# A change to a kernel

A Trainium2 kernel in raw Bass. Each change is traced through the code before it is run; then its result is given, and at the end why.

## The inputs

From the reference program:

~~~python
kernel_name = 'mk_seq_preln_d1_jaxref_r8_99ad74'
_drawn_inputs = setup_inputs
def setup_inputs(seed: int=0):
    np.random.seed(seed)
    _w = jnp.asarray
    def _L0_attn_setup():
        import jax, jax.numpy as jnp
        import numpy as np
        import math
        HIDDEN = 512
        NUM_HEADS = 32
        HEAD_DIM = HIDDEN // NUM_HEADS
        SCALE = 1.0 / HEAD_DIM
        def _alibi_slopes(n_heads: int) -> np.ndarray:
            cp2 = 2 ** math.floor(math.log2(n_heads))
            base = 2 ** (-2 ** (-(math.log2(cp2) - 3)))
            slopes = base ** np.arange(1, cp2 + 1, dtype=np.float32)
            if cp2 != n_heads:
                extra_base = 2 ** (-2 ** (-(math.log2(2 * cp2) - 3)))
                n_rem = min(cp2, n_heads - cp2)
                extra = extra_base ** np.arange(1, 1 + 2 * n_rem, 2, dtype=np.float32)
                slopes = np.concatenate([slopes, extra])
            return slopes.astype(np.float32)
        key = jax.random.key(seed)
        k1, k2, k3, k4, k5 = jax.random.split(key, 5)
        B, S = (2, 256)
        return {'hidden_states': jax.random.normal(k1, (B, S, HIDDEN), dtype=jnp.float32), 'w_attn': jax.random.normal(k2, (HIDDEN, 3 * HIDDEN), dtype=jnp.float32) * 0.02, 'b_attn': jnp.zeros((3 * HIDDEN,), dtype=jnp.float32), 'w_proj': jax.random.normal(k3, (HIDDEN, HIDDEN), dtype=jnp.float32) * 0.02, 'b_proj': jnp.zeros((HIDDEN,), dtype=jnp.float32)}
    _L0_attn_in = _L0_attn_setup()
    def _L0_ffn_setup():
        import jax, jax.numpy as jnp
        import numpy as np
        HIDDEN = 512
        INTER = 1376
        key = jax.random.key(seed)
        k0, k1, k2, k3 = jax.random.split(key, 4)
        scale_h = 1.0 / np.sqrt(HIDDEN)
        scale_i = 1.0 / np.sqrt(INTER)
        return {'x': jax.random.normal(k0, (4, 32, HIDDEN), dtype=jnp.float32), 'w_gate': jax.random.normal(k1, (INTER, HIDDEN), dtype=jnp.float32) * scale_h, 'w_up': jax.random.normal(k2, (INTER, HIDDEN), dtype=jnp.float32) * scale_h, 'w_down': jax.random.normal(k3, (HIDDEN, INTER), dtype=jnp.float32) * scale_i}
    _L0_ffn_in = _L0_ffn_setup()
    _d = {'L0_attn_hidden_states': _L0_attn_in['hidden_states'], 'L0_attn_w_attn': _L0_attn_in['w_attn'], 'L0_attn_b_attn': _L0_attn_in['b_attn'], 'L0_attn_w_proj': _L0_attn_in['w_proj'], 'L0_attn_b_proj': _L0_attn_in['b_proj'], 'L0_ffn_w_gate': _L0_ffn_in['w_gate'], 'L0_ffn_w_up': _L0_ffn_in['w_up'], 'L0_ffn_w_down': _L0_ffn_in['w_down']}
    _x0 = _d['L0_attn_hidden_states']
    _d['L0_attn_hidden_states'] = jax.random.normal(jax.random.fold_in(jax.random.key(seed), 1), (4, 512, 512), dtype=_x0.dtype)
    del _x0
    return _d
def setup_inputs(seed=0):
    import zlib
    import numpy as np
    out = dict(_drawn_inputs(seed))
    spreads = {'L0_attn_b_attn': (0.0, 0.1), 'L0_attn_b_proj': (0.0, 0.1)}
    factors = {}
    for name, (base, spread) in spreads.items():
        noise = np.random.default_rng([zlib.crc32(name.encode()), seed]).standard_normal(out[name].shape)
        drawn = base * np.exp(spread * noise) if base else spread * noise
        out[name] = jnp.asarray(drawn.astype(out[name].dtype))
    for name, factor in factors.items():
        out[name] = (out[name] * factor).astype(out[name].dtype)
    return out
~~~

## The kernel

This version passes the check below. Parts that the changes do not touch are left out, as marked.

~~~python
from contextlib import ExitStack
import numpy as np
import concourse.bass as bass
from concourse import mybir
F32 = mybir.dt.float32
F32R = mybir.dt.float32r
BF16 = mybir.dt.bfloat16
ACT = mybir.ActivationFunctionType
ALU = mybir.AluOpType
AX = mybir.AxisListType
P = 128
B, S, D = 4, 512, 512
H, HD = 32, 16
F = 1376
KT = D // P
TT = S // P
HG = P // HD
G = H // HG
NQ = H // 4
QG = NQ // G
SLOTS = 4
FT = (F + P - 1) // P
EPS = 1e-5
NEG = -1e30
Q_TERM = (0, 1, 2, 0, 1, 0)
K_TERM = (0, 0, 0, 1, 1, 2)
TERMS = len(Q_TERM)
ROW_X = TERMS * HD
K_MAX = ROW_X + 1
K_SUM = ROW_X + 5
FINE = 32
N_FINE = S // FINE - 1
K_EXP = K_SUM + N_FINE
T_TILES, S_TILES = ((0,), (1, 3), (2,)), ((3,), (2,), (0, 1))
WIDE = (512, 512, 256)
COL0 = (0, 512, 1024)
NBLK = sum(WIDE) // P
BM_AT, BM_N = (12, 8, 3), (4, 3, 3)
PT_RING = 6
VH = HD + 1
HEADS, CHUNKS, GROUPS = B * H, B * NQ, B * G
AHEAD = 8
CB = CHUNKS // B
EARLY = 4
MADE = ((("V", 2, 0), ("V", 3, 0)), (("Q", 3, 0), ("K", 3, 0)), (("P", 0, -1), ("P", 1, -1)), (("P", 2, -1), ("P", 3, -1)),
        (("Q", 0, 1), ("K", 0, 1)), (("Q", 1, 1), ("K", 1, 1)), (("V", 0, 1), ("V", 1, 1)), (("Q", 2, 1), ("K", 2, 1)))
MADE_BANK = ((5, 7), (5, 7), (7, 5), (5, 7), (5, 7), (5, 7), (5, 7), (5, 7))
TOKENS_AT = {2: ((0, 5), (1, 5)), 3: ((2, 7), (3, 7))}
def made(c):
    return [(kind, c // CB + off, i) for kind, i, off in MADE[c % CB] if 0 <= c // CB + off < B]
def tile_sequence():
    seq = [(("T", 0, k), (0, 1, 2, 7)[k]) for k in range(KT)]
    seq += [(("Q", 0, 0), 5), (("K", 0, 0), 7), (("V", 0, 0), 3), (("V", 0, 1), 4), (("Q", 0, 1), 5), (("K", 0, 1), 7),
            (("Q", 0, 2), 5), (("K", 0, 2), 7)]
    for c in range(CHUNKS):
        if c // CB + 1 <= B:
            seq += [(("T", c // CB + 1, k), bank) for k, bank in TOKENS_AT.get(c % CB, ())]
        tiles = made(c)
        if tiles:
            seq += list(zip(tiles, MADE_BANK[c % CB]))
    return seq + [(("P", B - 1, t), (0, 1, 2, 7)[t]) for t in range(TT)]
SEQ = tile_sequence()
TILE_AT = {tile: n for n, (tile, _) in enumerate(SEQ)}
BY_ACT = "TQKV"
BY_DVE = "TQKP"
def act_reads(*tile):
    return sum(kind in BY_ACT for (kind, _, _), _ in SEQ[:TILE_AT[tile] + 1])
def dve_reads(*tile):
    return sum(kind in BY_DVE for (kind, _, _), _ in SEQ[:TILE_AT[tile] + 1])
def tiles_done(*tile):
    return TILE_AT[tile] + 1
def before_in_bank(*tile):
    n = TILE_AT[tile]
    earlier = [t for t, bank in SEQ[:n] if bank == SEQ[n][1]]
    return earlier[-1] if earlier else None
def tile_bank(*tile):
    return SEQ[TILE_AT[tile]][1]
def group_made(b, g):
    return [t for t, _ in SEQ if t[0] == "K"].index(("K", b, g))
def slopes():
    start = 2.0 ** (-(2.0 ** -(np.log2(H) - 3)))
    return (start ** np.arange(1, H + 1, dtype=np.float32)).astype(np.float32)
def bf16_part(x):
    return (x.view(np.uint32) & np.uint32(0xFFFF0000)).view(np.float32)
# ... lines 85 to 93 left out
    step = np.arange(1, N_FINE + 1)[:, None]
    later = (of == step).astype(np.float32)
    before = np.where(of < step, np.float32(NEG), np.float32(0.0))
    return np.concatenate(parts), np.concatenate([np.stack([pos, one, pos, one, pos]), later, before])
def rounds(b, per, k=0):
    return (b + 1) * per + k
def wait_apart(eng, apart, semaphore, value):
    eng.wait_ge(semaphore, value)
    eng.sem_inc(apart, 1)
def statistics(dve, src, stats, t):
    return dve.bn_stats(stats[:, t, :], src[:, t, :])
def moments(dve, stats, mv, moments_ready):
    for t in range(TT):
        last = dve.bn_aggr(mv[:, t, :], stats[:, t, :])
    last.then_inc(moments_ready, 1)
def normalise(dve, src, dst, mv, rstd, moments_ready, rstd_ready, count):
    dve.wait_ge(moments_ready, count)
    dve.wait_ge(rstd_ready, count)
    for t in range(TT):
        last = dve.tensor_scalar(dst[:, t, :], src[:, t, :], mv[:, t, 0:1], rstd[:, t:t + 1], ALU.subtract, ALU.mult)
    return last
def inverse_deviation(pool, mv, rstd, minus_half, moments_ready, var_ready, rstd_ready, count):
    pool.wait_ge(moments_ready, count)
    pool.tensor_scalar(mv[:, :, 1], mv[:, :, 1], EPS, None, ALU.add).then_inc(var_ready, 1)
    pool.wait_ge(var_ready, count)
    pool.tensor_tensor(rstd[:, :], mv[:, :, 1], minus_half[:, :], ALU.pow).then_inc(rstd_ready, 1)
def inverse_deviation_apart(pool, apart, mv, rstd, minus_half, moments_ready, var_ready, rstd_ready, count):
    wait_apart(pool, apart, moments_ready, count)
    pool.tensor_scalar(mv[:, :, 1], mv[:, :, 1], EPS, None, ALU.add).then_inc(var_ready, 1)
    pool.wait_ge(var_ready, count)
    pool.tensor_tensor(rstd[:, :], mv[:, :, 1], minus_half[:, :], ALU.pow).then_inc(rstd_ready, 1)
def need(eng, semaphore, value):
    if value > 0:
        eng.wait_ge(semaphore, value)
def kernel_body(nc, x_d, wqkv_d, bqkv_d, wproj_d, bproj_d, wgu_d, wd_d, qx_d, kx_d, out_d):
    with ExitStack() as whole:
        bank = [whole.enter_context(nc.psum_tensor(f"bank{i}", [P, 512], F32)) for i in range(8)]
        ident = whole.enter_context(nc.sbuf_tensor("ident", [P, P], F32))
        minus_half = whole.enter_context(nc.sbuf_tensor("minus_half", [P, TT], F32))
        fT_hi = whole.enter_context(nc.sbuf_tensor("fT_hi", [P, KT, S], F32R))
        fT_lo = whole.enter_context(nc.sbuf_tensor("fT_lo", [P, KT, S], F32R))
        xt = whole.enter_context(nc.sbuf_tensor("xt", [P, TT, D], F32))
        wgu_early = [xt[:, 2 * i:2 * i + 2, :].rearrange("p c (k m) -> p c k m", k=KT) for i in range(2)]
        w_hi = whole.enter_context(nc.sbuf_tensor("w_hi", [P, KT * 3 * D], F32R))
        w_lo = whole.enter_context(nc.sbuf_tensor("w_lo", [P, KT * 3 * D], F32R))
# ... lines 139 to 141 left out
        early_in = [whole.enter_context(nc.semaphore(f"early_in{i}")) for i in range(2)]
        x1_stored = [whole.enter_context(nc.semaphore(f"x1_stored{i}")) for i in range(2)]
        tokens_dram = nc.dram_tensor("tokens_dram", [B, TT, P, D], F32, kind="Internal").ap()
# ... lines 145 to 148 left out
def attention(nc, x_d, wqkv_d, bqkv_d, wproj_d, bproj_d, qx_d, kx_d, tokens_dram, bank, ident, minus_half, fT_hi, fT_lo,
              xt, wgu_d, wgu_early, early_in, x1_stored, w_hi, w_lo, wgu_e_hi, wgu_e_lo, gu_hi, gu_lo):
    x_v = x_d.rearrange("b (t p) d -> b t p d", p=P)
    stack_dram = nc.dram_tensor("stack_dram", [2, GROUPS, TERMS, P, S], BF16, kind="Internal").ap()
    slopes_dram = nc.dram_tensor("slopes_dram", [3, H, S], BF16, kind="Internal").ap()
    k_rows_dram = nc.dram_tensor("k_rows_dram", [K_EXP - ROW_X, S], BF16, kind="Internal").ap()
    q_rows_dram = nc.dram_tensor("q_rows_dram", [N_FINE, S], BF16, kind="Internal").ap()
    inv_dram = nc.dram_tensor("inv_dram", [GROUPS, HG, S], F32, kind="Internal").ap()
    pv_dram = nc.dram_tensor("pv_dram", [GROUPS, QG * P, S], F32, kind="Internal").ap()
    with ExitStack() as ctx:
        def sb(name, shape, dt=F32):
            return ctx.enter_context(nc.sbuf_tensor(name, shape, dt))
        def sem(name):
            return ctx.enter_context(nc.semaphore(name))
        wqkv_hi = w_hi[:, :].rearrange("p (k n) -> p k n", k=KT)
        wqkv_lo = w_lo[:, :].rearrange("p (k n) -> p k n", k=KT)
        wproj_hi = sb("wproj_hi", [P, KT, D], F32R)
        wproj_lo = sb("wproj_lo", [P, KT, D], F32R)
        bias_qkv = sb("bias_qkv", [P, 3 * G])
        bproj = sb("bproj", [P, D])
        identb = sb("identb", [P, P], BF16)
        mask_qk = sb("mask_qk", [P, P], BF16)
        stats = sb("stats", [P, TT, 6])
        mv = sb("mv", [P, TT, 2])
        rstd = sb("rstd", [P, TT])
        aT_hi = sb("aT_hi", [P, G, S], F32R)
        aT_lo = sb("aT_lo", [P, G, S], F32R)
        scratch = sb("scratch", [P, 4 * S])
        part = scratch[:, 0:3 * S].bitcast(BF16).rearrange("p (c a s) -> p c a s", c=2, a=3)
        rest = scratch[:, 3 * S:4 * S]
        wgu_raw = [scratch[:, 2 * S * f:2 * S * (f + 1)].rearrange("p (c k m) -> p c k m", c=2, k=KT) for f in range(2)]
        wgu_raw += wgu_early
        silu = scratch[:, 0:2 * S].rearrange("p (f s) -> p f s", f=2)
        gu = scratch[:, 2 * S:4 * S].rearrange("p (f s) -> p f s", f=2)
        q_st = sb("q_st", [P, SLOTS, 4, S], BF16)
        k_st = sb("k_st", [P, SLOTS, 4, S], BF16)
        pt = sb("pt", [P, PT_RING, NBLK * P])
        v_nat = sb("v_nat", [P, 2, TT, H * VH + 2 * HD - VH])
        bm = sb("bm", [P, 4, TT * TT])
        mx = sb("mx", [P, 4, TT])
        mparts = sb("mparts", [P, 2, 4 * TT], BF16)
        mt = sb("mt", [2 * 4 * TT, 2, P], BF16)
        weighed = sb("weighed", [P, 4, S])
        pv_raw = weighed[:, 0:2, :]
        attnT = weighed[:, 2, :]
        sums = weighed[:, 3, :]
        row_sums = sb("row_sums", [P, HG * S // P])
        xr_ring = sb("xr", [P, 2, D])
        def xr(b, t):
            if b == B - 1 and t >= 2:
                return pt[:, t, 0:D]
            return xr_ring[:, t % 2, :]
# ... lines 201 to 204 left out
        kx_raw = pt_flat[ROW_X:K_EXP, n + S:n + 2 * S]
        qx_sb = q_st[0:3 * H, SLOTS - 1, 0, :]
        kx_sb = q_st[ROW_X:K_EXP, SLOTS - 1, 1, :]
        qm_raw = pt_flat[0:N_FINE, n + 2 * S:n + 3 * S]
        qm_sb = q_st[0:N_FINE, SLOTS - 1, 2, :]
        rows_in = sem("rows_in")
        bias_in = sem("bias_in")
# ... lines 212 to 215 left out
        zeroed = sem("zeroed")
        masks_made = sem("masks_made")
# ... lines 218 to 225 left out
        step_done = sem("step_done")
# ... lines 227 to 237 left out
        s_done = sem("s_done")
        s_maxed = sem("s_maxed")
        m_ready = sem("m_ready")
# ... lines 241 to 266 left out
        GATE_BANK = (3, 5)
        block = ctx.enter_context(nc.Block())
        QU = 3 * 4
        STACK_INCS = 3 * 16
        HALVES = 2
        HS = S // HALVES
        PARTS_INCS = 3 * 16
        LAST = GROUPS - 1
        def sums_of(c):
            return c // 2 - 1 if c % 2 == 0 and c >= 2 else None
        def loaded_at(c):
            at = {1: (-1, 3), 3: (0, 0), 5: (0, 1), 7: (0, 2)}.get(c % CB)
            return group_of(c, at)
        def divided_at(c):
            at = {1: (-1, 3), 4: (0, 0), 6: (0, 1), 7: (0, 2)}.get(c % CB)
            return group_of(c, at)
        def late(c):
            return c % CB in (1, 7)
        def divides(c, i):
            half = i - (2 if late(c) else 1)
            return (divided_at(c), half) if divided_at(c) is not None and half in range(HALVES) else None
        def highs(c, i):
            if i == 0 and late(c - 1) and c > 0 and divided_at(c - 1) is not None:
                return divided_at(c - 1), 1
            half = i - (3 if late(c) else 2)
            return (divided_at(c), half) if c < CHUNKS and divided_at(c) is not None and half in range(HALVES) else None
        def lows(c, i):
            if c > 0 and divided_at(c - 1) is not None and i < 2:
                if late(c - 1):
                    return [(divided_at(c - 1), i)]
                if (c - 1) % CB == 4 and i == 0:
                    return [(divided_at(c - 1), 1)]
            if i == 3 and c < CHUNKS and divided_at(c) is not None and not late(c):
                return [(divided_at(c), half) for half in range(1 if c % CB == 4 else HALVES)]
            return []
        def group_of(c, at):
            if at is None or c // CB + at[0] < 0:
                return None
            return (c // CB + at[0]) * G + at[1]
        def tokens_at(c, i):
            b = c // CB + 1
            if c % CB in TOKENS_AT and i < 2 and b <= B:
                return b, TOKENS_AT[c % CB][i][0]
            return None
        def statistics_at(c):
            if c == 0:
                return 1
            return c // CB + 2 if c % CB == 5 and c // CB + 2 <= B else None
        def normalised_at(c):
            if c == 1:
                return 1
            return c // CB + 1 if c % CB == 0 and c // CB >= 1 else None
        @block.sync
        def _(sp):
# ... lines 321 to 344 left out
            def store_parts(kind, b, g):
                c, n = "QK".index(kind), group_made(b, g)
                q_parts, k_parts = part[:, 0, :, :], part[:, 1, :, :]
                sources = ((q_parts[:, 0:3, :], q_parts[:, 0:2, :], q_parts[:, 0:1, :]),
                           [k_parts[:, i:i + 1, :].broadcast_to([P, m, S]) for i, m in enumerate((3, 2, 1))])
                sp.wait_ge(p3_done, 2 * n + c + 1)
                for r, m, src in zip((0, 3, 5), (3, 2, 1), sources[c]):
                    sp.dma_start(stack_dram[c, b * G + g, r:r + m].rearrange("r p s -> p r s"), src).then_inc(parts_stored[c], 16)
            def load_stacks(c):
                a, at, s = c // QG, c % QG * 4, c % SLOTS
                need(sp, t_done, QU * (c + 1 - SLOTS))
                n = group_made(a // G, a % G)
                for i, st in enumerate((q_st, k_st)):
                    sp.wait_ge(parts_stored[i], (n + 1) * PARTS_INCS)
                    sp.dma_start(st[0:ROW_X, s, :, :], stack_dram[i, a].rearrange("r (e h) s -> (r e) h s", h=HG)
                                 [:, at:at + 4, :]).then_inc(stacked[s], 16)
                h = 4 * c % H
                sp.dma_start(q_st[ROW_X:K_SUM:2, s, :, :], slopes_dram[:, h:h + 4, :]).then_inc(stacked[s], 16)
            def load_tokens(b):
                sp.wait_ge(tile_done, tiles_done("T", b - 1, KT - 1))
                if b == B:
                    for s in x1_stored:
                        sp.wait_ge(s, TT // 2 * 16)
                for t in range(TT):
                    sp.dma_start(xt[:, t, :], x_v[b, t] if b < B else tokens_dram[0, t]).then_inc(x_in[t], 16)
            def store_pv(c):
                sp.wait_ge(pv_copied, c + 1)
                sp.dma_start(pv_dram[c // QG, c % QG * P:(c % QG + 1) * P, :], pv_raw[:, c % 2, :]).then_inc(pv_stored[c % 2], 16)
            def load_row_sums(a):
                for i in range(2):
                    sp.wait_ge(pv_stored[i], (a + 1) * 16)
                sp.dma_start(row_sums[:, :], pv_dram[a].rearrange("(h e) (a s) -> h e a s", e=2 * HD, a=P // HG)
                             [:, HD, :, :]).then_inc(row_sums_in, 16)
            def store_inverses(a):
                sp.wait_ge(inverted, a + 1)
                sp.dma_start(inv_dram[a].rearrange("h (a s) -> h a s", a=P // HG), row_sums[:, :]).then_inc(inv_stored, 16)
            def load_group(a):
                rows = pv_dram[a].rearrange("(h e) s -> h e s", e=2 * HD)
                if a < LAST:
                    sp.wait_ge(inv_stored, (a + 1) * 16)
                    sums_src = inv_dram[a].rearrange("h (o s) -> h o s", o=1).broadcast_to([HG, HD, S])
                else:
                    for i in range(2):
                        sp.wait_ge(pv_stored[i], (a + 1) * 16)
                    sums_src = rows[:, HD:HD + 1, :].broadcast_to([HG, HD, S])
                need(sp, attn_split, a * HALVES)
                sp.dma_start(sums[:, :], sums_src).then_inc(attn_in, 16)
                sp.dma_start(attnT[:, :], rows[:, 0:HD, :]).then_inc(attn_in, 16)
            def load_residual(b, t):
                need(sp, x1_stored[t % 2], 16 * (2 * b + t // 2) if b < B - 1 or t < 2 else 0)
                if b == B - 1 and t >= 2:
                    sp.wait_ge(pv_done, CHUNKS - 1)
                    sp.wait_ge(xr_biased, b * TT + t - 1)
                sp.dma_start(xr(b, t), x_v[b, t]).then_inc(xr_in[t % 2], 16)
            def store_tokens(b, t):
                sp.wait_ge(dve_read, dve_reads("P", b, t))
                sp.dma_start(tokens_dram[b, t], xr(b, t)).then_inc(x1_stored[t % 2], 16)
# ... lines 402 to 463 left out
                if c == CHUNKS - 1:
                    load_residual(B - 1, 2)
                    load_residual(B - 1, 3)
            store_pv(CHUNKS - 1)
            load_group(LAST)
            for t in range(TT):
                store_tokens(B - 1, t)
        @block.gpsimd
        def _(pool):
            for m in (ident, identb, mask_qk):
                pool.memset(m[:, :], 0.0).then_inc(zeroed, 1)
            pool.memset(minus_half[:, :], -0.5).then_inc(zeroed, 1)
            pool.memset(bm[:, :, :], NEG).then_inc(zeroed, 1)
            pool.memset(v_nat[:, :, :, :], 1.0).then_inc(zeroed, 1)
            pool.wait_ge(zeroed, 6)
            for m in (ident, identb):
                pool.affine_select(out=m[:, :], in_=m[:, :], compare_op=ALU.not_equal, fill=1.0, base=0,
                                   pattern=[[-1, P]], channel_multiplier=1).then_inc(masks_made, 1)
            pool.affine_select(out=mask_qk[:, :], in_=mask_qk[:, :], compare_op=ALU.is_ge, fill=NEG, base=0,
                               pattern=[[-1, P]], channel_multiplier=1).then_inc(masks_made, 1)
            def reciprocal_deviation(b):
                inverse_deviation(pool, mv, rstd, minus_half, moments_ready, var_ready, rstd_ready, b + 1)
            def third_part(kind, b, g):
                c, n = "QK".index(kind), group_made(b, g)
                pool.wait_ge(p2_done, 2 * n + c + 1)
                pool.tensor_tensor(part[:, c, 2, :], rest[:, :], part[:, c, 1, :], ALU.subtract).then_inc(p3_done, 1)
            def clear_future(h):
                head = pt[:, h % PT_RING, :]
                pool.wait_ge(exp_done, 3 * h + 2)
                blocks = head[:, 0:2 * S].rearrange("p (t q) -> p t q", t=2)[:, :, 0:P]
                pool.affine_select(out=blocks, in_=blocks, compare_op=ALU.is_ge, fill=0.0, base=0,
                                   pattern=[[0, 2], [1, P]], channel_multiplier=-1).then_inc(masked, 1)
                pool.wait_ge(exp_done, 3 * h + 3)
                blocks = head[:, 2 * S - P:2 * S + P].rearrange("p (t q) -> p t q", t=2)
                pool.affine_select(out=blocks, in_=blocks, compare_op=ALU.is_ge, fill=0.0, base=0,
                                   pattern=[[0, 2], [1, P]], channel_multiplier=-1).then_inc(masked, 1)
            def add_bias(b, t):
                pool.wait_ge(xr_in[t % 2], 16 * (2 * b + t // 2 + 1))
                pool.tensor_tensor(xr(b, t), xr(b, t), bproj[:, :], ALU.add).then_inc(xr_biased, 1)
            reciprocal_deviation(0)
            for k in range(2):
# ... lines 505 to 538 left out
        def _(act):
            for k in range(KT):
                act.wait_ge(wqk_in[k], 16)
                act.copy(wqkv_hi[:, k, 0:2 * D], wqkv_raw[:, k, 0:2 * D]).then_inc(w_hi_done, 1)
            def transposed_hi(b, k):
                act.wait_ge(tile_done, tiles_done("T", b, k))
                act.copy(fT_hi[:, k, :], bank[tile_bank("T", b, k)][:, :]).then_inc(act_read, 1)
            def first_part(kind, b, g):
                c, n = "QK".index(kind), group_made(b, g)
                act.wait_ge(tile_done, tiles_done(kind, b, g))
                need(act, parts_stored[c], n * PARTS_INCS)
                act.activation(part[:, c, 0, :], bank[tile_bank(kind, b, g)][:, :], ACT.Identity,
                               bias=bias_qkv[:, c * G + g:c * G + g + 1]).then_inc(act_read, 1)
            def second_part(kind, b, g):
                c = "QK".index(kind)
                act.wait_ge(dve_read, dve_reads(kind, b, g))
                act.copy(part[:, c, 1, :], rest[:, :]).then_inc(p2_done, 1)
            def copy_values(b, t):
                act.wait_ge(tile_done, tiles_done("V", b, t))
                need(act, pv_done, (b - 1) * CB)
                act.copy(v_nat[:, b % 2, t, 0:H * VH].rearrange("p (h e) -> p h e", e=VH)[:, :, 0:HD],
                         bank[tile_bank("V", b, t)][:, :].rearrange("p (h e) -> p h e", e=HD)).then_inc(act_read, 1)
            def read_tile(kind, b, i):
                if kind == "V":
                    copy_values(b, i)
                if kind in "QK":
                    first_part(kind, b, i)
            def exponential(h, k):
                if h == 0 and k == 0:
                    act.wait_ge(w_split, 2)
                    act.wait_ge(rows_cast, 3)
                    act.wait_ge(w_split_v, v_split_count())
                if h >= PT_RING and k == 0:
                    act.wait_ge(pv_done, (h - PT_RING) // 4 + 1)
                act.wait_ge(t_done, 3 * h + k + 1)
                act.activation(pt[:, h % PT_RING, COL0[k]:COL0[k] + WIDE[k]], bank[3 + (3 * h + k) % 2][:, 0:WIDE[k]],
                               ACT.Exp, scale=1.0 / HD).then_inc(exp_done, 1)
            def copy_pv(c):
                if c == 0:
                    act.wait_ge(w_split_v, v_split_count() + 1)
                act.wait_ge(pv_done, c + 1)
                need(act, pv_stored[c % 2], c // 2 * 16)
                act.copy(pv_raw[:, c % 2, :], bank[6][:, :]).then_inc(pv_copied, 1)
            def attention_hi(a, i):
                b, g = a // G, a % G
                at = slice(i * HS, (i + 1) * HS)
                if b > 0 and i == 0:
                    act.wait_ge(tile_done, tiles_done("P", b - 1, TT - 1))
                act.wait_ge(attn_ready, a * HALVES + i + 1)
                act.activation(aT_hi[:, g, at], attnT[:, at], ACT.Identity,
                               bias=bias_qkv[:, 2 * G + g:2 * G + g + 1]).then_inc(attn_hi, 1)
            def place_maxima(c):
                n = 4 * TT
                act.wait_ge(m_copied, c + 1)
                for a in range(2):
                    row = ROW_X + 1 + 2 * a
                    act.dma_start(q_st[row:row + 1, c % SLOTS, :, :].rearrange("p h (t n) -> p (h t) n", n=P),
                                  mt[a * n:(a + 1) * n, c % 2, :]).then_inc(m_placed[c % 2], 16)
            def weight_hi(f, c):
                act.wait_ge(raw_in[f], 16)
                act.copy(wgu_e_hi[:, f, c, :, :], wgu_raw[f][:, c, :, :]).then_inc(early_hi_done, 1)
            def gate(f):
                act.wait_ge(gate_done, f + 1)
                act.wait_ge(early_lo_done, 2 * EARLY)
                need(act, gu_done, f - 1)
                act.activation(silu[:, f % 2, :], bank[GATE_BANK[f % 2]][:, :], ACT.Silu).then_inc(silu_done, 1)
            def high(f):
                act.wait_ge(gu_done, f + 1)
                act.copy(gu_hi[:, f, :], gu[:, f % 2, :]).then_inc(gu_hi_done, 1)
            for k in range(KT):
                transposed_hi(0, k)
            act.wait_ge(wv_in, 16)
            act.copy(wqkv_hi[:, :, 2 * D:3 * D], wqkv_raw[:, :, 2 * D:3 * D]).then_inc(w_hi_done, 1)
            act.wait_ge(bias_in, 16)
            for kind in "QK":
                first_part(kind, 0, 0)
                second_part(kind, 0, 0)
            act.wait_ge(wproj_in, 16)
            act.copy(wproj_hi[:, :, :], wproj_raw[:, :, :]).then_inc(w_hi_done, 1)
            copy_values(0, 0)
            copy_values(0, 1)
# ... lines 620 to 665 left out
        def _(dve):
            first_steps = [0]
            def first_step(ins):
                first_steps[0] += 1
                ins.then_inc(w_split_v, 1)
                dve.wait_ge(w_split_v, first_steps[0])
            steps = [0]
            def step(ins):
                steps[0] += 1
                ins.then_inc(step_done, 1)
                dve.wait_ge(step_done, steps[0])
# ... lines 677 to 691 left out
            def transposed_lo(b, k):
                dve.wait_ge(act_read, act_reads("T", b, k))
                dve.tensor_tensor(fT_lo[:, k, :], bank[tile_bank("T", b, k)][:, :], fT_hi[:, k, :].bitcast(F32),
                                  ALU.subtract).then_inc(dve_read, 1)
            def remainder(kind, b, g):
                c, n = "QK".index(kind), group_made(b, g)
                dve.wait_ge(act_read, act_reads(kind, b, g))
                need(dve, p3_done, 2 * n + c)
                dve.scalar_tensor_tensor(out=rest[:, :], in0=bank[tile_bank(kind, b, g)][:, :],
                                         scalar=bias_qkv[:, c * G + g:c * G + g + 1], in1=part[:, c, 0, :],
                                         op0=ALU.add, op1=ALU.subtract).then_inc(dve_read, 1)
            def add_projection(b, t):
                dve.wait_ge(tile_done, tiles_done("P", b, t))
                dve.wait_ge(xr_biased, b * TT + t + 1)
                dve.tensor_tensor(xr(b, t), bank[tile_bank("P", b, t)][:, :], xr(b, t), ALU.add).then_inc(dve_read, 1)
            def read_tile(kind, b, i):
                if kind in "QK":
                    remainder(kind, b, i)
                if kind == "P":
                    add_projection(b, i)
            def block_maxima(h, k):
                dve.wait_ge(s_done, 3 * h + k + 1)
                dve.tensor_reduce(bm[:, h % 4, BM_AT[k]:BM_AT[k] + BM_N[k]],
                                  bank[k][:, 0:BM_N[k] * P].rearrange("p (n q) -> p n q", q=P), AX.X,
                                  ALU.max).then_inc(s_maxed, 1)
            def row_maxima(c):
                dve.wait_ge(s_maxed, QU * (c + 1))
                step(dve.tensor_reduce(mx[:, :, :], bm[:, :, :].rearrange("p h (t n) -> p (h t) n", n=TT), AX.X, ALU.max))
                flat = mx[:, :, :].rearrange("p h t -> p (h t)")
                step(dve.tensor_scalar(mparts[:, 0, :], flat, -1.0, None, ALU.mult))
                dve.scalar_tensor_tensor(out=mparts[:, 1, :], in0=flat, scalar=-1.0, in1=mparts[:, 0, :],
                                         op0=ALU.mult, op1=ALU.subtract).then_inc(m_ready, 1)
            def copy_maxima(c):
                dve.wait_ge(m_done, c + 1)
                need(dve, m_placed[c % 2], c // 2 * 32)
                dve.tensor_copy(mt[:, c % 2, :], bank[6][0:2 * 4 * TT, 0:P // 2].bitcast(BF16)).then_inc(m_copied, 1)
            def invert_sums(q):
                dve.wait_ge(attn_in, GROUPS * 32)
                return dve.reciprocal(sums[:, q * P:(q + 1) * P], sums[:, q * P:(q + 1) * P])
            def divide(a, i):
                at = slice(i * HS, (i + 1) * HS)
                dve.wait_ge(attn_in, (a + 1) * 32)
                dve.tensor_tensor(attnT[:, at], attnT[:, at], sums[:, at], ALU.mult).then_inc(attn_ready, 1)
            def attention_lo(a, i):
                b, g = a // G, a % G
                at = slice(i * HS, (i + 1) * HS)
                dve.wait_ge(attn_hi, a * HALVES + i + 1)
                dve.scalar_tensor_tensor(out=aT_lo[:, g, at], in0=attnT[:, at],
                                         scalar=bias_qkv[:, 2 * G + g:2 * G + g + 1],
                                         in1=aT_hi[:, g, at].bitcast(F32),
                                         op0=ALU.add, op1=ALU.subtract).then_inc(attn_split, 1)
            def invert_row_sums(a):
                dve.wait_ge(row_sums_in, (a + 1) * 16)
                dve.reciprocal(row_sums[:, :], row_sums[:, :]).then_inc(inverted, 1)
            def token_statistics(b, t):
                dve.wait_ge(x_in[t], (b + 1) * 16)
                last = statistics(dve, xt, stats, t)
                if t == TT - 1:
                    step(last)
                    moments(dve, stats, mv, moments_ready)
            def normalise_tokens(b, t):
                dve.wait_ge(moments_ready, b + 1)
                dve.wait_ge(rstd_ready, b + 1)
                dve.tensor_scalar(xt[:, t, :], xt[:, t, :], mv[:, t, 0:1], rstd[:, t:t + 1], ALU.subtract,
                                  ALU.mult).then_inc(normed, 1)
            def weight_lo(f, c):
                dve.wait_ge(early_hi_done, 2 * f + c + 1)
                dve.tensor_tensor(wgu_e_lo[:, f, c, :, :], wgu_raw[f][:, c, :, :], wgu_e_hi[:, f, c, :, :].bitcast(F32),
                                  ALU.subtract).then_inc(early_lo_done, 1)
            def gated(f):
                dve.wait_ge(silu_done, f + 1)
                dve.wait_ge(up_done, f + 1)
                need(dve, gu_hi_done, f - 1)
                dve.tensor_tensor(gu[:, f % 2, :], bank[GATE_BANK[f % 2] + 1][:, :], silu[:, f % 2, :],
                                  ALU.mult).then_inc(gu_done, 1)
                dve.wait_ge(gu_hi_done, f + 1)
                dve.tensor_tensor(gu_lo[:, f, :], gu[:, f % 2, :], gu_hi[:, f, :].bitcast(F32),
                                  ALU.subtract).then_inc(gu_lo_done, 1)
# ... lines 770 to 793 left out
                    def scored(k):
                        if ahead < HEADS:
                            block_maxima(ahead, k)
# ... lines 797 to 799 left out
                            if (tile[0], tile[2]) != ("P", 2):
# ... lines 801 to 808 left out
                            if (tile[0], tile[2]) == ("P", 2):
                                read_tile(*tile)
                        for tile in made(c - 1)[1:]:
                            if (tile[0], tile[2]) != ("P", 3):
# ... lines 813 to 853 left out
        def _(pe):
            pe.wait_ge(masks_made, 3)
            def free(*tile):
                before = before_in_bank(*tile)
                if before is not None:
                    if before[0] in BY_ACT:
                        pe.wait_ge(act_read, act_reads(*before))
                    if before[0] in BY_DVE:
                        pe.wait_ge(dve_read, dve_reads(*before))
                return bank[tile_bank(*tile)]
            def transpose_tokens(b, k):
                pe.wait_ge(normed, TT * b + 1)
                out = free("T", b, k)
                for t in range(TT):
                    last = pe.transpose(out[:, t * P:(t + 1) * P], xt[:, t, k * P:(k + 1) * P], ident[:, :])
                last.then_inc(tile_done, 1)
            def project(kind, b, i, lo=0, hi=3 * KT):
                out = free(kind, b, i) if lo == 0 else bank[tile_bank(kind, b, i)]
                if lo == 0 and kind in "QKV":
                    pe.wait_ge(dve_read, dve_reads("T", b, KT - 1))
                if lo == 0 and (kind, b) == ("P", B - 1):
                    pe.wait_ge(s_maxed, 3 * HEADS)
                for p in range(lo, hi):
                    k, n = p // 3, p % 3
# ... lines 878 to 888 left out
                    else:
                        at = "QK".index(kind) * D + i * P
                        w, a = ((wqkv_hi, fT_hi), (wqkv_hi, fT_lo), (wqkv_lo, fT_hi))[n]
                        last = pe.matmul(out[:, :], w[:, k, at:at + P], a[:, k, :], start=(p == 0),
                                         stop=(p == 3 * KT - 1))
                if hi == 3 * KT:
                    last.then_inc(tile_done, 1)
            def between(c, lo, hi):
                tiles = made(c)
                if c >= CHUNKS - 2:
                    k = c - (CHUNKS - 2)
                    for p in range(lo, min(hi, 3 * TT)):
                        project("P", B - 1, p // 3, 3 * k + p % 3, 3 * k + p % 3 + 1)
                elif tiles:
                    if lo < 3 * KT:
                        project(*tiles[0], lo, min(hi, 3 * KT))
                    if hi > 3 * KT:
                        project(*tiles[1], max(lo - 3 * KT, 0), hi - 3 * KT)
            def scores(h, k):
                if h >= HEADS:
                    return
                c, s = h // 4, h // 4 % SLOTS
                if h == 0 and k == 0:
                    pe.wait_ge(k_rows_in, 32)
                    pe.wait_ge(dve_read, dve_reads("T", 0, KT - 1))
                if h % 4 == 0 and k == 0:
                    pe.wait_ge(stacked[s], (c // SLOTS + 1) * STACK_INCS)
                need(pe, s_maxed, 3 * h + k - 2)
                at = 0
                for t in S_TILES[k]:
                    n = (t + 1) * P
                    pe.matmul(bank[k][:, at:at + n], q_st[0:K_MAX, s, h % 4, t * P:(t + 1) * P],
                              k_st[0:K_MAX, s, h % 4, 0:n], start=True, stop=False)
                    last = pe.matmul(bank[k][:, at + n - P:at + n], identb[:, :], mask_qk[:, :],
                                     start=False, stop=True)
                    at += n
                last.then_inc(s_done, 1)
            def transpose_maxima(c):
                need(pe, pv_copied, c - 1)
                pe.wait_ge(m_ready, c + 1)
                pe.transpose(bank[6][0:2 * 4 * TT, 0:P // 2].bitcast(BF16),
                             mparts[:, :, :].rearrange("p a n -> p (a n)"), identb[:, :]).then_inc(m_done, 1)
            def shifted_scores(h, k):
                c, s = h // 4, h // 4 % SLOTS
                if h == 0 and k == 0:
                    pe.wait_ge(act_read, act_reads("V", 0, 1))
                if h % 4 == 0 and k == 0:
                    pe.wait_ge(m_placed[c % 2], (c // 2 + 1) * 32)
                u = 3 * h + k
                need(pe, exp_done, u - 1)
                for t in T_TILES[k][::-1]:
                    n = S - t * P
                    at = S - P if t == 3 else 0
                    last = pe.matmul(bank[3 + u % 2][:, at:at + n], k_st[0:K_EXP, s, h % 4, t * P:(t + 1) * P],
                                     q_st[0:K_EXP, s, h % 4, t * P:S], start=True, stop=True)
                last.then_inc(t_done, 1)
            def weigh_values(c, tiles):
                b = c // CB
                for t in tiles:
                    if t == 0:
                        pe.wait_ge(masked, 8 * c + 7)
                        pe.wait_ge(act_read, act_reads("V", b, TT - 1))
                        pe.wait_ge(m_copied, min(c + 2, CHUNKS))
                    if t == 1:
                        pe.wait_ge(masked, 8 * c + 8)
                    at = (0, 4 * P, 8 * P, 7 * P)[t]
                    n = S - t * P
                    for j in range(4):
                        v = (4 * c + j) % H * VH
                        last = pe.matmul(bank[6][32 * j:32 * j + 32, t * P:S], v_nat[:, b % 2, t, v:v + 2 * HD],
                                         pt[:, (4 * c + j) % PT_RING, at:at + n], start=(t == 0), stop=(t == 2))
                    if t == 2:
                        last.then_inc(pv_done, 1)
            for k in range(KT):
                transpose_tokens(0, k)
            pe.wait_ge(w_split, 2)
            pe.wait_ge(w_split_v, qk_split_count())
            project("Q", 0, 0)
            project("K", 0, 0)
            pe.wait_ge(w_split_v, v_split_count())
            project("V", 0, 0)
            project("V", 0, 1)
# ... lines 971 to 1008 left out
            def project_block(k):
                for t in range(TT):
                    project("P", B - 1, t, 3 * k, 3 * k + 3)
# ... lines 1012 to 1018 left out
def qk_split_count():
    return 1 + KT - 2
def v_split_count():
    return qk_split_count() + 1
def exact_product(pe, out, operands, start=True, stop=True):
    passes = [p for a_hi, a_lo, b_hi, b_lo in operands for p in ((a_hi, b_hi), (a_hi, b_lo), (a_lo, b_hi))]
    for i, (a, c) in enumerate(passes):
        last = pe.matmul(out[:, :], a, c, start=(start and i == 0), stop=(stop and i == len(passes) - 1))
    return last
def ffn(nc, tokens_dram, wgu_d, wd_d, out_d, bank, ident, minus_half, hT_hi, hT_lo, wgu_early, early_in, x1_stored,
        wgu_e_hi, wgu_e_lo, gu_hi, gu_lo):
    out_v = out_d.rearrange("b (t p) d -> b t p d", p=P)
    RAW = 3
    T_BANK = (6, 7, 4, 5)
    with ExitStack() as ctx:
        def sb(name, shape, dt=F32):
            return ctx.enter_context(nc.sbuf_tensor(name, shape, dt))
        def sem(name):
            return ctx.enter_context(nc.semaphore(name))
        wgu_late_hi = sb("wgu_hi", [P, FT - EARLY, 2, KT, P], F32R)
        wgu_late_lo = sb("wgu_lo", [P, FT - EARLY, 2, KT, P], F32R)
        def wgu_hi(f, c):
            return wgu_e_hi[:, f, c, :, :] if f < EARLY else wgu_late_hi[:, f - EARLY, c, :, :]
        def wgu_lo(f, c):
            return wgu_e_lo[:, f, c, :, :] if f < EARLY else wgu_late_lo[:, f - EARLY, c, :, :]
# ... lines 1044 to 1054 left out
        GU = EARLY
# ... lines 1056 to 1083 left out
        DOWN_SPLIT = {4: (4, 5), 5: (6,), 6: (7,), 7: (8,), 8: (9,), 9: (10,)}
        DOWN_BEHIND = {4: (0, 1), 5: (2, 3), 6: (4, 5), 7: (6,), 8: (7,), 9: (8,), 10: (9,)}
# ... lines 1086 to 1090 left out
            def load_gate_up(f):
                slot = (f - EARLY) % RAW
                if f >= EARLY + RAW:
                    sp.wait_ge(wgu_lo_done, 2 * (f - EARLY - RAW + 1))
                sp.dma_start(wgu_raw[slot], wgu_d[f]).then_inc(wgu_in[slot], 16)
            def load_down(f):
                if f >= RAW:
                    sp.wait_ge(wd_lo_done, f - RAW + 1)
                sp.dma_start(wd_raw[:, f % RAW, :], wd_d[f]).then_inc(wd_in[f % RAW], 16)
# ... lines 1100 to 1126 left out
        def _(pool):
            pool.sem_inc(var_ready, 1)
            pool.sem_inc(rstd_ready, 1)
            with pool.Fori(0, B) as b:
                inverse_deviation_apart(pool, apart["pool"], mv, rstd, minus_half, moments_ready, var_ready, rstd_ready, b + 2)
        @block.scalar
        def _(act):
            for s, n in ((hi_done, KT), (silu_done, FT + EARLY), (gu_hi_done, FT + EARLY)):
                act.sem_inc(s, n)
            def gate_up_hi(f):
                slot, turn = (f - EARLY) % RAW, (f - EARLY) // RAW
                act.wait_ge(wgu_in[slot], 16 * (turn + 1))
                for c in range(2):
                    act.copy(wgu_hi(f, c), wgu_raw[slot][:, c, :, :]).then_inc(wgu_hi_done, 1)
            def down_hi(f):
                act.wait_ge(wd_in[f % RAW], 16 * (f // RAW + 1))
                act.copy(wd_hi[:, f, :], wd_raw[:, f % RAW, :]).then_inc(wd_hi_done, 1)
            def transposed_hi(n):
                for k in range(KT):
                    act.wait_ge(t_done, n * KT + k + 1)
                    act.copy(hT_hi[:, k, :], bank[T_BANK[k]][:, :]).then_inc(hi_done, 1)
            def run_block(b):
                def gate(f):
                    act.wait_ge(gate_done, rounds(b, FT, f + 1))
                    act.wait_ge(gu_done, rounds(b, FT, f - 1))
                    act.activation(silu[:, f % 2, :], bank[4 + 2 * (f % 2)][:, :], ACT.Silu).then_inc(silu_done, 1)
                def high(f):
                    act.wait_ge(gu_done, rounds(b, FT, f + 1))
                    act.wait_ge(down_done, rounds(b, FT, f - GU + 1))
                    act.copy(gu_hi[:, f % GU, :], gu[:, f % 2, :]).then_inc(gu_hi_done, 1)
                for f in range(EARLY if isinstance(b, int) else 0, FT):
                    gate(f)
# ... lines 1159 to 1175 left out
        def _(dve):
# ... lines 1177 to 1179 left out
            def gate_up_lo(f):
                slot = (f - EARLY) % RAW
                for c in range(2):
                    dve.wait_ge(wgu_hi_done, 2 * (f - EARLY) + c + 1)
                    dve.tensor_tensor(wgu_lo(f, c), wgu_raw[slot][:, c, :, :], wgu_hi(f, c).bitcast(F32),
                                      ALU.subtract).then_inc(wgu_lo_done, 1)
            def down_lo(f):
                dve.wait_ge(wd_hi_done, f + 1)
                dve.tensor_tensor(wd_lo[:, f, :], wd_raw[:, f % RAW, :], wd_hi[:, f, :].bitcast(F32),
                                  ALU.subtract).then_inc(wd_lo_done, 1)
            def token_statistics(n, t):
                dve.wait_ge(hn_in[t], (n + 1) * 16)
                statistics(dve, hn, stats, t).then_inc(stats_made, 1)
            def token_moments(n):
                wait_apart(dve, apart["dve"], stats_made, (n + 1) * TT)
                moments(dve, stats, mv, moments_ready)
            def normalised(n):
                normalise(dve, hn, hn, mv, rstd, moments_ready, rstd_ready, n + 1).then_inc(normed, 1)
            def transposed_lo(n):
                for k in range(KT):
                    dve.wait_ge(hi_done, n * KT + k + 1)
                    dve.tensor_tensor(hT_lo[:, k, :], bank[T_BANK[k]][:, :], hT_hi[:, k, :].bitcast(F32),
                                      ALU.subtract).then_inc(lo_done, 1)
            def run_block(b):
# ... lines 1204 to 1227 left out
                for t in range(TT):
                    dve.wait_ge(sum_done, b * TT + t + 1)
                    dve.tensor_tensor(x1[:, t, :], bank[t][:, :], x1[:, t, :], ALU.add).then_inc(out_ready, 1)
            gate_up_lo(EARLY)
            down_lo(0)
# ... lines 1233 to 1240 left out
        def _(pe):
            for s, n in ((t_done, KT), (gate_done, FT + EARLY), (up_done, FT + EARLY), (down_done, FT)):
                pe.sem_inc(s, n)
            def transpose_tokens(b):
                pe.wait_ge(normed, b + 2)
                for k in range(KT):
                    if k in (0, 2):
                        pe.wait_ge(gu_done, rounds(b, FT, FT - 1 + k // 2))
                    for t in range(TT):
                        last = pe.transpose(bank[T_BANK[k]][:, t * P:(t + 1) * P], hn[:, t, k * P:(k + 1) * P], ident[:, :])
                    last.then_inc(t_done, 1)
            def run_block(b):
                def gate_up(f):
                    if f == 0:
                        pe.wait_ge(lo_done, (b + 1) * KT)
                    for c, done in enumerate((gate_done, up_done)):
                        if isinstance(b, int):
                            pe.wait_ge(wgu_lo_done, 2 * (f - EARLY) + c + 1)
                        pe.wait_ge(gu_done, rounds(b, FT, f - 1))
                        exact_product(pe, bank[4 + 2 * (f % 2) + c],
                                      [(wgu_hi(f, c)[:, k, :], wgu_lo(f, c)[:, k, :], hT_hi[:, k, :], hT_lo[:, k, :])
                                       for k in range(KT)]).then_inc(done, 1)
                def down(f):
# ... lines 1264 to 1268 left out
                    for t in range(TT):
# ... lines 1270 to 1273 left out
                        if f == FT - 1:
                            last.then_inc(sum_done, 1)
                    if f < FT - 1:
                        last.then_inc(down_done, 1)
                    else:
                        pe.wait_ge(sum_done, b * TT + TT)
# ... lines 1280 to 1295 left out
def kernel(**inputs):
    from concourse import bacc
    from concourse.bass_utils import run_bass_kernel_spmd
    def given(name):
        return np.ascontiguousarray(inputs["L0_" + name])
    def padded(w):
        return np.concatenate([w, np.zeros((FT * P - F, D), w.dtype)])
# ... lines 1303 to 1306 left out
    def stacked_order(w):
        qk = w[..., :2 * D].reshape(*w.shape[:-1], 2 * G, HG, HD).swapaxes(-1, -2).reshape(*w.shape[:-1], 2 * D)
        return np.ascontiguousarray(np.concatenate([qk, w[..., 2 * D:]], -1))
# ... lines 1310 to 1316 left out
    args = [nc.dram_tensor(n, a.shape, mybir.dt.from_np(a.dtype), kind="ExternalInput").ap() for n, a in arrays.items()]
    out = nc.dram_tensor("out", (B, S, D), F32, kind="ExternalOutput").ap()
# ... lines 1319 to 1321 left out
~~~

## The check

Each version is built for the chip and then run in the instruction-level simulator with its race detector on. The run must end, and the outputs must be finite and agree with the reference within bounds. A version can fail by a data race, a semaphore race, a deadlock, NaN or inf, wrong values, a read of memory that it has not written, or a refusal by the build. The simulator fills memory that was never written with NaN and refuses most reads of bytes that still belong to an earlier tile.

## Change 1, to the kernel above

~~~diff
--- before.py
+++ after.py
@@ -35,7 +35,6 @@
 WIDE = (512, 512, 256)
 COL0 = (0, 512, 1024)
 NBLK = sum(WIDE) // P
-BM_AT, BM_N = (12, 8, 3), (4, 3, 3)
 PT_RING = 6
 VH = HD + 1
 HEADS, CHUNKS, GROUPS = B * H, B * NQ, B * G
@@ -167,7 +166,7 @@
         bias_qkv = sb("bias_qkv", [P, 3 * G])
         bproj = sb("bproj", [P, D])
         identb = sb("identb", [P, P], BF16)
-        mask_qk = sb("mask_qk", [P, P], BF16)
+        mask_qk = sb("mask_qk", [P, S], BF16)
         stats = sb("stats", [P, TT, 6])
         mv = sb("mv", [P, TT, 2])
         rstd = sb("rstd", [P, TT])
@@ -183,8 +182,7 @@
         q_st = sb("q_st", [P, SLOTS, 4, S], BF16)
         k_st = sb("k_st", [P, SLOTS, 4, S], BF16)
         pt = sb("pt", [P, PT_RING, NBLK * P])
-        v_nat = sb("v_nat", [P, 2, TT, H * VH + 2 * HD - VH])
-        bm = sb("bm", [P, 4, TT * TT])
+        v_all = sb("v_nat", [P, 2 * TT * H * VH + 2 * HD - VH])
         mx = sb("mx", [P, 4, TT])
         mparts = sb("mparts", [P, 2, 4 * TT], BF16)
         mt = sb("mt", [2 * 4 * TT, 2, P], BF16)
@@ -473,13 +471,12 @@
             for m in (ident, identb, mask_qk):
                 pool.memset(m[:, :], 0.0).then_inc(zeroed, 1)
             pool.memset(minus_half[:, :], -0.5).then_inc(zeroed, 1)
-            pool.memset(bm[:, :, :], NEG).then_inc(zeroed, 1)
-            pool.memset(v_nat[:, :, :, :], 1.0).then_inc(zeroed, 1)
-            pool.wait_ge(zeroed, 6)
+            pool.memset(v_all[:, :], 1.0).then_inc(zeroed, 1)
+            pool.wait_ge(zeroed, 5)
             for m in (ident, identb):
                 pool.affine_select(out=m[:, :], in_=m[:, :], compare_op=ALU.not_equal, fill=1.0, base=0,
                                    pattern=[[-1, P]], channel_multiplier=1).then_inc(masks_made, 1)
-            pool.affine_select(out=mask_qk[:, :], in_=mask_qk[:, :], compare_op=ALU.is_ge, fill=NEG, base=0,
+            pool.affine_select(out=mask_qk[:, S - P:S], in_=mask_qk[:, S - P:S], compare_op=ALU.is_ge, fill=NEG, base=0,
                                pattern=[[-1, P]], channel_multiplier=1).then_inc(masks_made, 1)
             def reciprocal_deviation(b):
                 inverse_deviation(pool, mv, rstd, minus_half, moments_ready, var_ready, rstd_ready, b + 1)
@@ -556,7 +553,8 @@
             def copy_values(b, t):
                 act.wait_ge(tile_done, tiles_done("V", b, t))
                 need(act, pv_done, (b - 1) * CB)
-                act.copy(v_nat[:, b % 2, t, 0:H * VH].rearrange("p (h e) -> p h e", e=VH)[:, :, 0:HD],
+                at = (b % 2 * TT + t) * H * VH
+                act.copy(v_all[:, at:at + H * VH].rearrange("p (h e) -> p h e", e=VH)[:, :, 0:HD],
                          bank[tile_bank("V", b, t)][:, :].rearrange("p (h e) -> p h e", e=HD)).then_inc(act_read, 1)
             def read_tile(kind, b, i):
                 if kind == "V":
@@ -710,13 +708,20 @@
                 if kind == "P":
                     add_projection(b, i)
             def block_maxima(h, k):
+                if (h, k) == (0, 0):
+                    dve.wait_ge(masks_made, 3)
+                if h % 4 == 0 and k == 0:
+                    need(dve, m_ready, h // 4)
                 dve.wait_ge(s_done, 3 * h + k + 1)
-                dve.tensor_reduce(bm[:, h % 4, BM_AT[k]:BM_AT[k] + BM_N[k]],
-                                  bank[k][:, 0:BM_N[k] * P].rearrange("p (n q) -> p n q", q=P), AX.X,
-                                  ALU.max).then_inc(s_maxed, 1)
+                at = 0
+                for t in S_TILES[k]:
+                    n = (t + 1) * P
+                    last = dve.tensor_tensor_reduce(bank[k][:, at:at + n], bank[k][:, at:at + n], mask_qk[:, S - n:S], 1.0, NEG,
+                                                    ALU.add, ALU.max, mx[:, h % 4, t:t + 1])
+                    at += n
+                last.then_inc(s_maxed, 1)
             def row_maxima(c):
                 dve.wait_ge(s_maxed, QU * (c + 1))
-                step(dve.tensor_reduce(mx[:, :, :], bm[:, :, :].rearrange("p h (t n) -> p (h t) n", n=TT), AX.X, ALU.max))
                 flat = mx[:, :, :].rearrange("p h t -> p (h t)")
                 step(dve.tensor_scalar(mparts[:, 0, :], flat, -1.0, None, ALU.mult))
                 dve.scalar_tensor_tensor(out=mparts[:, 1, :], in0=flat, scalar=-1.0, in1=mparts[:, 0, :],
@@ -917,10 +922,8 @@
                 at = 0
                 for t in S_TILES[k]:
                     n = (t + 1) * P
-                    pe.matmul(bank[k][:, at:at + n], q_st[0:K_MAX, s, h % 4, t * P:(t + 1) * P],
-                              k_st[0:K_MAX, s, h % 4, 0:n], start=True, stop=False)
-                    last = pe.matmul(bank[k][:, at + n - P:at + n], identb[:, :], mask_qk[:, :],
-                                     start=False, stop=True)
+                    last = pe.matmul(bank[k][:, at:at + n], q_st[0:K_MAX, s, h % 4, t * P:(t + 1) * P],
+                                     k_st[0:K_MAX, s, h % 4, 0:n], start=True, stop=True)
                     at += n
                 last.then_inc(s_done, 1)
             def transpose_maxima(c):
@@ -954,8 +957,8 @@
                     at = (0, 4 * P, 8 * P, 7 * P)[t]
                     n = S - t * P
                     for j in range(4):
-                        v = (4 * c + j) % H * VH
-                        last = pe.matmul(bank[6][32 * j:32 * j + 32, t * P:S], v_nat[:, b % 2, t, v:v + 2 * HD],
+                        v = ((b % 2 * TT + t) * H + (4 * c + j) % H) * VH
+                        last = pe.matmul(bank[6][32 * j:32 * j + 32, t * P:S], v_all[:, v:v + 2 * HD],
                                          pt[:, (4 * c + j) % PT_RING, at:at + n], start=(t == 0), stop=(t == 2))
                     if t == 2:
                         last.then_inc(pv_done, 1)
~~~

### Trace

1. Hunks in order.
- Constants: `BM_AT, BM_N` are removed.
- Buffers: `mask_qk` grows from [128,128] to [128,512] BF16. `v_nat` becomes the flat `v_all`, and `bm` goes.
- Pool: the `bm` memset is dropped, `zeroed` is awaited at 5, and the affine select works on `mask_qk[:, S - P:S]`.
- ACT: `copy_values` uses a flat offset.
- DVE: `block_maxima` becomes one `tensor_tensor_reduce` per token tile, in place in banks 0, 1, 2, with its accumulator into `mx`. It gains waits on `masks_made` and `m_ready`. `row_maxima` loses its reduce.
- PE: `scores` loses the mask matmul, and `weigh_values` uses a flat offset.

2. Pool counts. The increments on `zeroed` are ident, identb, mask_qk (3), minus_half (4), `v_all` (5). The wait is 5, so all five are in before the selects. Three selects raise `masks_made` to 3, which `pe.wait_ge(masks_made, 3)` and the new DVE wait both expect. The zeros in columns 0..383 come from the memset, which lies before those increments through `pool.wait_ge(zeroed, 5)`.

3. Mask content. The select keeps 0 where p - j >= 0 and fills NEG elsewhere, with j counted from column 384. For t=3, n=512, the slice is 0:512, with the triangle on keys 384..511. For t=2, n=384, the slice is 128:512, with the triangle on the last 128. For t=1 it is 256:512, and for t=0 it is 384:512. Each matches the place `at + n - P:at + n` that the removed matmul used. The values are the same 0 or bf16(-1e30).

4. Do the maxima reach the right `mx` elements? Head h, k=0 handles t=3 from bank 0 columns 0..511. k=1 handles t=2 from bank 1 columns 0..383. k=2 handles t=0 at columns 0..127, then t=1 at 128..383. Accumulators go to `mx[:, h % 4, t:t + 1]`, so 16 elements are written per chunk, each once. The old table gave k=2 blocks 3, 4, 5: block 3 was row t=0, and blocks 4 and 5 were t=1. Flattened order (h t) is unchanged, so the `mparts` order holds. The start value NEG never exceeds a row's diagonal score.

5. Operand legality. There is one PSUM input (`bank[k]`, F32), one SBUF input (BF16), an F32 PSUM output and an F32 SBUF accumulator. The Trainium skill's PSUM page allows VectorE at most one tensor input from PSUM and wants a 4-byte write dtype; both hold. With only one SBUF tensor input, the different-quadrant hang cannot arise. Output and input patterns are identical, so each element is read where it is written. The argument order scale, scalar, op0, op1, accumulator is read from the call: (in0 + mask) times 1.0, max from NEG. The Trainium skill does not say what the builder's signature is.

6. PE against the new PSUM writes. Does DVE now write a bank while PE refills it? `scores(h, k)` waits `s_maxed` >= 3h+k-2. For h=1, k=0 that is 1, the increment after (0,0). For h=5, k=2 it is 15, the increment of (4,2), index 14. For h=127, k=2 it is 381, which is (126,2). For k=2 only the second instruction increments, on the strictly FIFO VectorE, so its completion covers the first; `moments` signals its four `bn_aggr` the same way. The other direction is `dve.wait_ge(s_done, 3 * h + k + 1)`. The last users of banks 0, 1, 2 in `attention` are the final P tiles, behind `pe.wait_ge(s_maxed, 3 * HEADS)`.

7. Accumulation bits. Each tile is now one matmul with start and stop. In bank 2 the second start clears the bits of the first tile's columns but not their data. No later matmul adds there, so clearing is harmless. The operand rows 0:97 are unchanged.

8. `mx` hazards on DVE. Read after write: `row_maxima` waits `s_maxed` >= 12(c+1), which the twelve units of chunk c supply; for c=0 that is 12. It also covers the accumulator of t=1 at (3,2). Write after read: `mx` is last read by the instruction raising `m_ready` to c+1. `block_maxima(4(c+1), 0)` waits `m_ready` >= c+1: h=4 waits 1, h=124 waits 31, and h=0 waits nothing. Can this self-wait hang? Only if `row_maxima(c)` is issued after head 4c+4's first unit. The DVE loop that places it is left out. The earlier `bm` was also indexed `h % 4`, so that placement would have overwritten chunk c's block maxima before they were reduced. The printed buffers therefore point to `row_maxima(c)` first.

9. Flat V offsets. Size is 2*4*32*17 + 15 = 4367. The ACT slot (b%2, t) starts at (b%2*4+t)*544, and PE uses the same base plus head*17. The largest read is (255*17)+32 = 4367, exactly the end. Column 16 of each head stays 1.0 from the memset, because the copy writes only `[:, :, 0:HD]`.

10. The lost padding. Head 31 reads 15 columns past its slot. For t=0..2 those are slot t+1 of the same batch, all copied, since `act_reads("V", b, TT - 1)` is awaited at t==0. For b=1, t=3 they are the trailing 15 ones. For b=0, t=3 the read is 2159:2191 and slot (1,0) starts at 2176, where `copy_values(1, 0)` writes. The values land in rows 17..31 of the head's 32 PSUM rows; `load_group` takes 0:HD and row HD only, so numbers are safe.

11. Is that read ordered with the write? V(1,0) is made at c=6 in bank 5, and `copy_values(1, 0)` has no pv wait (value 0). The reader is `weigh_values(7, ...)`, t=3. It sits behind `masked` >= 63, which the pool raises after `exp_done` >= 95, the exponentials of head 31. The tile after V(1,0) in bank 5 is Q(1,2), made at c=7, and `free` makes PE wait for `act_reads("V", 1, 0)` before it starts. `exponential` for head 34 needs `pv_done` 8, so chunk 7 is weighed around the change to trip 8, after `between(7, 0, ...)` would begin. Either route, ACT's FIFO order or `free`, puts the copy before the read. The exact trip order lies in left-out PE and ACT lines. Batch 2 to 3 repeats this at c=22 and 23, with `copy_values(3, 0)` behind `pv_done` 16. When batch 2 writes slot (0,0), `pv_done` >= 8 frees it; batch 1's reads end in the padding, not there.

12. First readers of `v_all`. ACT writes after the memset through `masks_made` -> PE -> `tile_done`. The wait of 5 includes that memset, so no stale ones overwrite V.

13. Space per partition: mask +768 B, `bm` -256 B, V -(4472-4367)*4 = -420 B, net +92 B. The total cannot be formed from the printed lines, and the growth is small.

14. Weighing. The mask arithmetic, counts and bank hand-offs close. The riskiest new access is head 31's 15-column overrun into the next batch's slot, closed by `pe.wait_ge(act_read, act_reads(*before))` for Q(1,2) in bank 5 and by the `masked` wait. What remains is the unseen loop order, for a data race there or a self-wait on `m_ready`. The forecast is that the version passes.

Verdict before the run: it passes the check (chance of passing: 80 in 100).

### Result

The version passed the check. It also gave the right result on a Trainium2 chip.

## Why change 1 passed

A near version failed with a data race:

~~~text
RaceCondition: Single-core race (core 0)
WRITE(mx) without proper synchronization with prior op READ(mx) which is DVE instruction #61, but this WRITE is only synchronized with DVE instructions through #60.
Prior Instruction I-2880 : DVE TensorScalarPtr wait:S[step_done]>=1 out=[dt.bfloat16@mparts_set+16:[[32, 128], [1, 16]]] in=[dt.float32@mx_set:[[16, 128], [1, 16]], -1, dt.bfloat16@mparts_set:[[32, 128], [1, 16]]] op0=AluOpType.mult reverse0=False op1=AluOpType.subtract reverse1=False apply_transpose=False is_tensor_scalar_addr=False is_scalar_tensor_tensor=True is_tensor_tensor_scan=False negate_second_output=False  update:S[m_ready]++1
[cut]
~~~

From that version to this one:

~~~diff
--- before.py
+++ after.py
@@ -711,4 +711,6 @@
                 if (h, k) == (0, 0):
                     dve.wait_ge(masks_made, 3)
+                if h % 4 == 0 and k == 0:
+                    need(dve, m_ready, h // 4)
                 dve.wait_ge(s_done, 3 * h + k + 1)
                 at = 0
~~~

The easiest place to break was `mx`. Change 1 makes `block_maxima` write `mx[:, h % 4, t:t + 1]` directly, so head 4(c+1) overwrites what `row_maxima(c)` reads in its last instruction. The line that protects it is `need(dve, m_ready, h // 4)`: that instruction raises `m_ready` to c+1, and head 4(c+1) waits for exactly c+1.

The near version lacks only that line and its `if`. Its message names READ(mx) by DVE instruction #61, I-2880, a TensorScalarPtr that updates `m_ready`, and a later WRITE(mx) synchronized only through #60. The wait `step_done` >= 1 makes this chunk 0. The writer is not printed; it is likely head 4's first reduce. `s_done`, raised by PE, did not order it after #61.

In the kernel before the change, `mx` was written only inside `row_maxima`, after `dve.wait_ge(s_maxed, QU * (c + 1))`. That wait covers DVE reduces issued after the earlier read, which likely ordered it.

The rule comes from the message: on VectorE the checker wants a wait or an explicit drain even for a write after a read on the same engine. The Trainium skill calls VectorE strict FIFO and measures only same-engine read after write as stale, so harm to the near version on a chip is unclear, not run.

The trace in hindsight. The forecast was right. Step 8 decided it: it paired the last read of `mx` with `m_ready` and recounted the waits, h=4 for 1, h=124 for 31, none at h=0. Step 14 ranked head 31's overrun as the riskiest access, while the near run failed on `mx`; step 8 had already covered that. Steps 8 and 11 rested on left-out loop order, step 5 on a guessed signature. The pass settles, for the simulator, the `m_ready` self-wait, the operands and the overrun into slot (1,0).

To carry over. When a VectorE reduction is changed to write straight into a buffer that a later VectorE instruction reads, find that buffer's last reader in the previous round and check that the first new write stands behind an explicit drain or a wait that covers that reader, even on the same engine.
